# A change to a kernel

A Trainium2 kernel in Tile for eight cores. Each change is traced through the code before it is run; then its result is given, and at the end why.

## The inputs

From the reference program:

~~~python
kernel_name = 'mk_adaln_d1_jaxref_r8_f36996'
_drawn_inputs = setup_float32
def setup_float32(seed: int=0):
    np.random.seed(seed)
    _w = jnp.asarray
    def _L0_attn_setup():
        import jax, jax.numpy as jnp
        import numpy as np
        NH = 16
        key = jax.random.key(0)
        ks = jax.random.split(key, 5)
        B, T, D = (2, 256, 256)
        scale = 0.02
        return {'x': jax.random.normal(ks[0], (B, T, D), dtype=jnp.float32), 'Wq': jax.random.normal(ks[1], (D, D), dtype=jnp.float32) * scale, 'Wk': jax.random.normal(ks[2], (D, D), dtype=jnp.float32) * scale, 'Wv': jax.random.normal(ks[3], (D, D), dtype=jnp.float32) * scale, 'Wo': jax.random.normal(ks[4], (D, D), dtype=jnp.float32) * scale}
    _L0_attn_in = _L0_attn_setup()
    def _L0_ffn_setup():
        import jax, jax.numpy as jnp
        import numpy as np
        TOP_K = 2
        key = jax.random.key(0)
        ks = jax.random.split(key, 5)
        B, S, D, F, E = (2, 128, 256, 512, 8)
        scale_in = 1.0 / np.sqrt(D)
        scale_f = 1.0 / np.sqrt(F)
        return {'hidden_states': jax.random.normal(ks[0], (B, S, D), dtype=jnp.float32), 'gate_w': jax.random.normal(ks[1], (D, E), dtype=jnp.float32) * scale_in, 'w1': jax.random.normal(ks[2], (E, D, F), dtype=jnp.float32) * scale_in, 'w3': jax.random.normal(ks[3], (E, D, F), dtype=jnp.float32) * scale_in, 'w2': jax.random.normal(ks[4], (E, F, D), dtype=jnp.float32) * scale_f}
    _L0_ffn_in = _L0_ffn_setup()
    _L0_c = _w((lambda *s: np.random.randn(*s).astype(np.float32) * 0.05)(4, 256))
    _L0_wmod = _w((lambda *s: np.random.randn(*s).astype(np.float32) * 0.05)(256, 6 * 256) * 256 ** (-0.5))
    _d = {'L0_attn_x': _L0_attn_in['x'], 'L0_attn_Wq': _L0_attn_in['Wq'], 'L0_attn_Wk': _L0_attn_in['Wk'], 'L0_attn_Wv': _L0_attn_in['Wv'], 'L0_attn_Wo': _L0_attn_in['Wo'], 'L0_ffn_gate_w': _L0_ffn_in['gate_w'], 'L0_ffn_w1': _L0_ffn_in['w1'], 'L0_ffn_w3': _L0_ffn_in['w3'], 'L0_ffn_w2': _L0_ffn_in['w2'], 'L0_c': _L0_c, 'L0_wmod': _L0_wmod}
    _x0 = _d['L0_attn_x']
    _d['L0_attn_x'] = jax.random.normal(jax.random.fold_in(jax.random.key(0), 1), (4, 512, 256), dtype=_x0.dtype)
    del _x0
    return _d
def setup_float32(seed=0):
    import zlib
    import numpy as np
    out = dict(_drawn_inputs(seed))
    spreads = {}
    factors = {'L0_attn_Wq': 8.0, 'L0_attn_Wk': 8.0, 'L0_attn_Wv': 8.0, 'L0_attn_Wo': 8.0}
    for name, (base, spread) in spreads.items():
        noise = np.random.default_rng([zlib.crc32(name.encode()), seed]).standard_normal(out[name].shape)
        drawn = base * np.exp(spread * noise) if base else spread * noise
        out[name] = jnp.asarray(drawn.astype(out[name].dtype))
    for name, factor in factors.items():
        out[name] = (out[name] * factor).astype(out[name].dtype)
    return out
def setup_inputs():
    return {k: jnp.asarray(v).astype(jnp.bfloat16) for k, v in setup_float32(0).items()}
~~~

## The kernel

This version passes the check below. Lines that stand in the diff are not repeated here, as marked.

~~~python
import numpy as np
import ml_dtypes
import concourse.bass as bass
from concourse import mybir
F32 = mybir.dt.float32
BF16 = mybir.dt.bfloat16
ACT = mybir.ActivationFunctionType
ALU = mybir.AluOpType
AX = mybir.AxisListType
NE = 8
def input_shard_spec():
    return {
        "L0_attn_x": (("core_a", "core_b"), None, None),
        "L0_c": (("core_a", "core_b"), None),
    }
def kernel(tc, ins, outs):
    nc = tc.nc
    x, c = ins["L0_attn_x"], ins["L0_c"]
    wq, wk, wv, wo = (ins["L0_attn_W" + n] for n in "qkvo")
    gw, w1, w3, w2 = (ins["L0_ffn_" + n] for n in ("gate_w", "w1", "w3", "w2"))
    wmod = ins["L0_wmod"]
    out = outs[0]
    p = np.arange(128)
    k32 = np.arange(32)
    cb = np.zeros((128, 456), np.float32)
    cb[:, 0:128] = np.eye(128)
    cb[:, 128:136] = np.arange(8)[None, :]
# ... lines 28 to 41 stand in the diff
        cf[h, :, 0] = 0.25 * even
        cf[h, :, 1] = 0.25 * (1 - even)
        cf[h, :, 2] = h
        cf[h, :, 3] = 1 - h
        cf[h, :, 4] = -30000.0 * (1 - h)
        cf[h, :, 5] = -30000.0 * h
    cft = nc.inline_tensor(cf.reshape(256, 6), name="const_f")
    pid = nc.sync.partition_id()
    h = nc.sync.snap(pid % 2)
# ... lines 51 to 66 stand in the diff
        wm = sb.tile([128, 2, 1536], BF16, name="wm")
        gws = sb.tile([128, 2, 8], BF16, name="gws")
        xr = x[0]
# ... lines 70 to 87 stand in the diff
            b = sb.tile([128, 2, 512], BF16, name=f"w3_{e}")
            d = sb.tile([128, 4, 256], BF16, name=f"w2_{e}")
            nc.sync.dma_start(out=a[:], in_=w1[e].rearrange("(k p) f -> p k f", p=128))
            nc.sync.dma_start(out=b[:], in_=w3[e].rearrange("(k p) f -> p k f", p=128))
            nc.sync.dma_start(out=d[:], in_=w2[e].rearrange("(k p) f -> p k f", p=128))
            w1s.append(a); w3s.append(b); w2s.append(d)
        ident = cbs[:, 0:128]
# ... lines 95 to 100 stand in the diff
        nc.vector.tensor_scalar(th[:], th[:], 0.5, 0.5, ALU.mult, ALU.add)
        nc.vector.tensor_tensor(sc[:], th[:], cT[:], ALU.mult)
        modp = pb([128, 12])
        mod = sb.tile([128, 12], F32, name="mod")
        def mod_cols(js):
            for j in js:
                for k in range(2):
                    nc.tensor.matmul(modp[:, j:j + 1], lhsT=wm[:, k, j * 128:(j + 1) * 128],
                                     rhs=sc[:, k:k + 1], start=(k == 0), stop=(k == 1))
        mod_cols(range(4))
        nc.vector.tensor_copy(mod[:, 0:2], modp[:, 0:2])
        nc.vector.tensor_scalar(mod[:, 2:4], modp[:, 2:4], 1.0, None, ALU.add)
        wT = sb.tile([128, 4, 2, 256], BF16, name="wT")
        def wtrans(w, src):
            t = pb([128, 2, 256], BF16)
            for k in range(2):
# ... lines 117 to 123 stand in the diff
        mhalf = sb.tile([128, 4], F32, name="mhalf")
        nc.gpsimd.memset(mhalf[:], -0.5)
        xn = sb.tile([128, 4, 256], BF16, name="xn")
        hT = sb.tile([128, 2, 512], BF16, name="hT")
        def rstd(dst, var, n):
            t = wkp.tile([128, n], F32, name="rt", tag=f"rt{n}")
            nc.vector.tensor_scalar(t[:], var, 1e-5, None, ALU.add)
            nc.gpsimd.tensor_tensor(dst, t[:], mhalf[:, 0:n], ALU.pow)
        for i in range(4):
            nc.vector.bn_stats(st[:, i, :], xb[:, i, :])
            nc.vector.bn_aggr(mv[:, i, :], st[:, i, :])
# ... lines 135 to 150 stand in the diff
        Vx = sb.tile([128, 2, 272], BF16, name="Vx")
        nc.gpsimd.memset(Va[:], 1.0)
# ... lines 153 to 263 stand in the diff
            nc.vector.tensor_tensor(mm[:, 2], mpd[:, cc, :, 1, :], mpa[:, cc], ALU.max)
            nc.vector.scalar_tensor_tensor(mm[:, 0], mpx[:, cc], cfs[:, 4:5], mpd[:, cc, :, 0, :], ALU.add, ALU.max)
            nc.vector.scalar_tensor_tensor(f(mm[:, 1]), f(mpx[:, cc]), cfs[:, 5:6], f(mm[:, 2]), ALU.add, ALU.max)
            nc.vector.tensor_scalar(f(mm[:, 2]), f(mm[:, 0]), cfs[:, 2:3], None, ALU.mult)
            nc.vector.scalar_tensor_tensor(f(mm[:, 2]), f(mm[:, 1]), cfs[:, 3:4], f(mm[:, 2]), ALU.mult, ALU.add)
            nc.vector.tensor_copy(mt[:, cc, :, :, 0:2], mm[:])
            t = pb([128, 3, 128], BF16)
# ... lines 271 to 337 stand in the diff
        def norm(cc):
            den = wkp.tile([128, 16], F32, name="den", tag="den")
            Ov = Os[cc][:].rearrange("p (s h d) -> p s h d", s=2, h=8)
            dv = den[:].rearrange("p (s h) -> p s h", s=2)
            nc.vector.reciprocal(dv, Ov[:, :, :, 16])
            for sl in range(2):
                nc.vector.tensor_tensor(zz[:, sl, cc * 128:(cc + 1) * 128].rearrange("p (h d) -> p h d", h=8),
                                        Ov[:, sl, :, 0:16], dv[:, sl].unsqueeze(2).to_broadcast([128, 8, 16]), ALU.mult)
        Vf = [Va[:, i].rearrange("p h d -> p (h d)") for i in range(4)]
        x2 = sb.tile([128, 2, 256], F32, name="x2")
        mine = sb.tile([128, 2, 256], BF16, name="mine")
        def finish_attn(s):
            z = zz[:, s]
            zT = wkp.tile([128, 2, 128], BF16, name="zT", tag="zT")
            t = pb([128, 2, 128], BF16)
            for k in range(2):
                nc.tensor.transpose(t[:, k, :], z[:, k * 128:(k + 1) * 128], ident)
            nc.vector.tensor_copy(zT[:], t[:])
            ap = pb([128, 256])
            for k in range(2):
                nc.tensor.matmul(ap[:], lhsT=zT[:, k, :], rhs=wT[:, 3, k, :], start=(k == 0), stop=(k == 1))
            nc.vector.tensor_tensor(x2[:, s, :], ap[:], xb[:, 2 * s, :], ALU.add)
        def ln2_gate(s):
            st2 = wkp.tile([128, 6], F32, name="st2", tag="st2")
            mv2 = wkp.tile([128, 2], F32, name="mv2", tag="mv2")
            rs2 = wkp.tile([128, 1], F32, name="rs2", tag="rs2")
            xn2 = wkp.tile([128, 256], BF16, name="xn2", tag="xn2")
            h2 = wkp.tile([128, 2, 128], BF16, name="h2", tag="h2")
            nc.vector.bn_stats(st2[:], x2[:, s, :])
            nc.vector.bn_aggr(mv2[:], st2[:])
            rstd(rs2[:], mv2[:, 1:2], 1)
            nc.vector.tensor_scalar(xn2[:], x2[:, s, :], mv2[:, 0:1], rs2[:], ALU.subtract, ALU.mult)
            t = pb([128, 2, 128], BF16)
            for k in range(2):
                nc.tensor.transpose(t[:, k, :], xn2[:, k * 128:(k + 1) * 128], ident)
            for k in range(2):
                nc.vector.tensor_scalar(h2[:, k, :], t[:, k, :], mod[:, 8 + k:9 + k], mod[:, 6 + k:7 + k],
                                        ALU.mult, ALU.add)
            lp = pb([128, 8])
            for k in range(2):
                nc.tensor.matmul(lp[:], lhsT=h2[:, k, :], rhs=gws[:, k, :], start=(k == 0), stop=(k == 1))
            lg = wkp.tile([128, 8], F32, name="lg", tag="lg")
            m8 = wkp.tile([128, 8], F32, name="m8", tag="m8")
            i8 = wkp.tile([128, 8], mybir.dt.uint32, name="i8", tag="i8")
            i8f = wkp.tile([128, 8], F32, name="i8f", tag="i8f")
            ex = wkp.tile([128, 8], F32, name="ex", tag="ex")
            dn = wkp.tile([128, 8], F32, name="dn", tag="dn")
            sm = wkp.tile([128, 1], F32, name="sm", tag="sm")
            nm = wkp.tile([128, 1], F32, name="nm", tag="nm")
            oh = wkp.tile([128, 2, 8], BF16, name="oh", tag="oh")
            sel = wkp.tile([128, 8], BF16, name="sel", tag="sel")
            posm = wkp.tile([128, 8], BF16, name="posm", tag="posm")
            cmb = wkp.tile([128, 8], BF16, name="cmb", tag="cmb")
            G = wkp.tile([128, 8, 64], BF16, name="G", tag="G", bufs=2)
            GW = wkp.tile([128, 8, 64], BF16, name="GW", tag="GW", bufs=2)
            nc.vector.tensor_copy(lg[:], lp[:])
            nc.vector.max(m8[:], lg[:])
            nc.vector.max_index(i8[:], m8[:], lg[:])
            nc.vector.tensor_copy(i8f[:], i8[:])
            for j in range(2):
                nc.vector.tensor_scalar(oh[:, j], iota8, i8f[:, j:j + 1], None, ALU.is_equal)
            nc.vector.tensor_tensor(sel[:], oh[:, 0], oh[:, 1], ALU.add)
            pp = pb([128, 8])
            nc.tensor.matmul(pp[:], lhsT=before, rhs=sel[:], start=True, stop=True)
            nc.vector.scalar_tensor_tensor(posm[:], pp[:], 1.0, sel[:], ALU.add, ALU.mult)
            nc.vector.tensor_tensor(G[:], iota64.unsqueeze(1).to_broadcast([128, 8, 64]),
                                    posm[:].unsqueeze(2).to_broadcast([128, 8, 64]), ALU.is_equal)
            nc.vector.tensor_scalar(nm[:], m8[:, 0:1], -0.5, None, ALU.mult)
            nc.scalar.activation(ex[:], m8[:], ACT.Tanh, bias=nm[:], scale=0.5)
            nc.vector.tensor_scalar(dn[:], ex[:], -1.0, 1.0, ALU.mult, ALU.add)
            nc.vector.reciprocal(dn[:], dn[:])
            nc.vector.scalar_tensor_tensor(ex[:], ex[:], 1.0, dn[:], ALU.add, ALU.mult)
            nc.vector.tensor_reduce(sm[:], ex[:], AX.X, ALU.add)
            nc.vector.reciprocal(sm[:], sm[:])
            nc.vector.tensor_scalar(ex[:, 0:2], ex[:, 0:2], sm[:], None, ALU.mult)
            nc.vector.tensor_scalar(cmb[:], oh[:, 0], ex[:, 0:1], None, ALU.mult)
            nc.vector.scalar_tensor_tensor(cmb[:], oh[:, 1], ex[:, 1:2], cmb[:], ALU.mult, ALU.add)
            nc.gpsimd.tensor_tensor(GW[:], G[:], cmb[:].unsqueeze(2).to_broadcast([128, 8, 64]), ALU.mult)
            return xn2, G, GW
        def ffn(s, xn2, G, GW):
            X = wkp.tile([128, 2, 512], BF16, name="X", tag="X", bufs=2)
# ... lines 419 to 429 stand in the diff
            nc.vector.tensor_copy(GT[:], gt[:])
            hids = []
            ys = []
            def down(pr):
                yp = pb([128, 256])
                for f in range(4):
                    for i in range(2):
# ... lines 437 to 458 stand in the diff
            down(3)
            acc = pb([128, 256])
# ... lines 461 to 494 stand in the diff
        r1 = ln2_gate(1)
        ffn(0, *r0)
        ffn(1, *r1)
        every = sb.tile([128, 8, 512], BF16, name="every")
        with tc.collective(replica_groups=[list(range(8))], shared_outs=[every[:]], sems=1) as cc:
            (recv,) = cc.sems
            cc.remote_dma_broadcast_einops(every[:], mine[:].rearrange("p s d -> p (s d)"), remote_sem=recv,
                                           repeat="R p f -> S p R f")
            cc.wait_inc(recv, 16, acquire=[every[:]])
        ev = every[:].rearrange("p (b h) (s d) -> p b h s d", h=2, s=2)
        for hh in range(2):
            for s in range(2):
                r0 = hh * 128 if s == 0 else (3 - hh) * 128
                nc.sync.dma_start(out=out[:, r0:r0 + 128, :].rearrange("b p d -> p b d"), in_=ev[:, :, hh, s, :])
~~~

## The check

Each version is built for the chip and then run in the instruction-level simulator with its race detector on. The run must end, and the outputs must be finite and agree with the reference within bounds. A version can fail by a data race, a semaphore race, a deadlock, NaN or inf, wrong values, a read of memory that it has not written, or a refusal by the build. The simulator fills memory that was never written with NaN and refuses most reads of bytes that still belong to an earlier tile. Tile gives a tile its slot at its first write; tiles of one tag take their slots in the order in which the code first writes them, while other ready work may be reordered; a deadlock over slots is found when the kernel is built.

## Change 1, to the kernel above

~~~diff
--- before.py
+++ after.py
@@ -28,14 +28,19 @@
     cb[:, 136:264] = (p[:, None] < p[None, :])
     cb[:, 264:328] = np.arange(1, 65)[None, :]
     cbt = nc.inline_tensor(cb.astype(ml_dtypes.bfloat16), name="const_bf")
-    ce = np.zeros((32, 14, 128), np.float32)
+    ce = np.zeros((32, 11, 128), np.float32)
     for g in range(4):
         ce[:, g, :] = (p[None, :] == 32 * g + k32[:, None])
-        ce[:, 4 + g, :] = np.where(p[None, :] > 32 * g + k32[:, None], -30000.0, 0.0)
-        ce[:, 8 + g, :] = np.where(p[None, :] < 32 * g + k32[:, None], -30000.0, 0.0)
-    ce[0, 12, :] = -1.0
-    ce[1, 13, :] = -1.0
-    cet = nc.inline_tensor(np.tile(ce.reshape(32, 14 * 128), (4, 1)).astype(ml_dtypes.bfloat16), name="const_mask")
+        ce[g, 4, :] = (p // 32 == g)
+        ce[g, 5, :] = np.where(p >= 32 * (g + 1), -30000.0, 0.0)
+    ce[:, 6, 0:32] = np.where(k32[None, :] > k32[:, None], -30000.0, 0.0)
+    ce[:, 6, 32:64] = np.where(k32[None, :] < k32[:, None], -30000.0, 0.0)
+    for par in range(2):
+        ce[par, 7 + par, :] = -1.0
+        ce[par, 9 + par, :] = -1.0
+        for g in range(1, 4):
+            ce[2 + g, 9 + par, :] = (p // 32 == g)
+    cet = nc.inline_tensor(np.tile(ce.reshape(32, 11 * 128), (4, 1)).astype(ml_dtypes.bfloat16), name="const_mask")
     cf = np.zeros((2, 128, 6), np.float32)
     even = ((p // 16) % 2 == 0).astype(np.float32)
     for h in range(2):
@@ -51,16 +56,16 @@
     with (
         tc.sbuf_pool(name="sb", bufs=1) as sb,
         tc.sbuf_pool(name="wk", bufs=3) as wkp,
-        tc.psum_pool(name="psA", bufs=3) as psA,
+        tc.psum_pool(name="psA", bufs=6) as psA,
         tc.psum_pool(name="psB", bufs=2) as psB,
     ):
-        def pa(dt=F32, n=1024):
+        def pa(dt=F32, n=512):
             return psA.tile([128, n], dt, name="pa", tag="a")
         def pb(shape, dt=F32):
             return psB.tile(shape, dt, name="pb", tag="b")
         xb = sb.tile([128, 4, 256], BF16, name="xb")
         cbs = sb.tile([128, 456], BF16, name="cbs")
-        ces = sb.tile([128, 14, 128], BF16, name="ces")
+        ces = sb.tile([128, 11, 128], BF16, name="ces")
         cfs = sb.tile([128, 6], F32, name="cfs")
         wn = sb.tile([128, 4, 2, 256], BF16, name="wn")
         cT = sb.tile([128, 2], BF16, name="cT")
@@ -70,18 +75,18 @@
         offs = [h * 128, (1 - h) * 128, (3 - h) * 128, (2 - 2 * h) * 128]
         for i in range(4):
             nc.sync.dma_start(out=xb[:, i, :], in_=xr[bass.ds(offs[i], 128), :])
-        nc.gpsimd.dma_start(out=cT[:], in_=c[0, :].rearrange("(k p) -> p k", p=128))
-        nc.scalar.dma_start(out=cbs[:], in_=cbt[:, :])
+        wmr = wmod.rearrange("(k p) n -> p k n", p=128)
+        nc.scalar.dma_start(out=cT[:], in_=c[0, :].rearrange("(k p) -> p k", p=128))
         nc.scalar.dma_start(out=wn[:, 1], in_=wk.rearrange("(k p) i -> p k i", p=128))
         nc.scalar.dma_start(out=wn[:, 0], in_=wq.rearrange("(k p) i -> p k i", p=128))
+        nc.gpsimd.dma_start(out=cbs[:], in_=cbt[:, :])
+        nc.scalar.dma_start(out=wm[:, :, 0:512], in_=wmr[:, :, 0:512])
         nc.sync.dma_start(out=cfs[:], in_=cft[bass.ds(h * 128, 128), :])
-        wmr = wmod.rearrange("(k p) n -> p k n", p=128)
-        nc.scalar.dma_start(out=wm[:, :, 0:512], in_=wmr[:, :, 0:512])
-        nc.scalar.dma_start(out=wn[:, 2], in_=wv.rearrange("(k p) i -> p k i", p=128))
-        nc.scalar.dma_start(out=wn[:, 3], in_=wo.rearrange("(k p) i -> p k i", p=128))
+        nc.sync.dma_start(out=ces[:].rearrange("p a b -> p (a b)"), in_=cet[:, :])
+        nc.sync.dma_start(out=wn[:, 2], in_=wv.rearrange("(k p) i -> p k i", p=128))
+        nc.gpsimd.dma_start(out=gws[:], in_=gw.rearrange("(k p) e -> p k e", p=128))
         nc.sync.dma_start(out=wm[:, :, 512:1536], in_=wmr[:, :, 512:1536])
-        nc.scalar.dma_start(out=ces[:].rearrange("p a b -> p (a b)"), in_=cet[:, :])
-        nc.gpsimd.dma_start(out=gws[:], in_=gw.rearrange("(k p) e -> p k e", p=128))
+        nc.sync.dma_start(out=wn[:, 3], in_=wo.rearrange("(k p) i -> p k i", p=128))
         w1s, w3s, w2s = [], [], []
         for e in range(NE):
             a = sb.tile([128, 2, 512], BF16, name=f"w1_{e}")
@@ -95,6 +100,9 @@
         iota8 = cbs[:, 128:136]
         before = cbs[:, 136:264]
         iota64 = cbs[:, 264:328]
+        warm = sb.tile([128, 1], F32, name="warm")
+        nc.gpsimd.memset(warm[:], 0.0)
+        nc.scalar.activation(warm[:], warm[:], ACT.Tanh)
         th = sb.tile([128, 2], F32, name="th")
         sc = sb.tile([128, 2], BF16, name="sc")
         nc.scalar.activation(th[:], cT[:], ACT.Tanh, scale=0.5)
@@ -117,7 +125,7 @@
                 for oc in range(2):
                     nc.tensor.transpose(t[:, k, oc * 128:(oc + 1) * 128],
                                         src[:, oc, k * 128:(k + 1) * 128], ident)
-            nc.vector.tensor_copy(wT[:, w], t[:])
+            nc.scalar.copy(wT[:, w], t[:])
         st = sb.tile([128, 4, 6], F32, name="st")
         mv = sb.tile([128, 4, 2], F32, name="mv")
         rs = sb.tile([128, 4], F32, name="rs")
@@ -135,16 +143,20 @@
         for w in (1, 0):
             wtrans(w, wn[:, w])
         rstd(rs[:], mv[:, :, 1], 4)
-        tp = pa(BF16).rearrange("p (k t) -> p k t", k=2)
+        nmr = sb.tile([128, 4], F32, name="nmr")
+        nc.vector.scalar_tensor_tensor(nmr[:], mv[:, :, 0], -1.0, rs[:], ALU.mult, ALU.mult)
+        tps = [pa(BF16, 512) for _ in range(2)]
         for i in range(4):
-            nc.vector.tensor_scalar(xn[:, i, :], xb[:, i, :], mv[:, i, 0:1], rs[:, i:i + 1],
-                                    ALU.subtract, ALU.mult)
-            for k in range(2):
-                nc.tensor.transpose(tp[:, k, i * 128:(i + 1) * 128], xn[:, i, k * 128:(k + 1) * 128], ident)
-        for k in range(2):
-            nc.vector.tensor_scalar(hT[:, k, :], tp[:, k, :], mod[:, 2 + k:3 + k], mod[:, k:k + 1],
-                                    ALU.mult, ALU.add)
-        wtrans(2, wn[:, 2])
+            if i % 2 == 0:
+                nc.vector.tensor_scalar(xn[:, i, :], xb[:, i, :], mv[:, i, 0:1], rs[:, i:i + 1],
+                                        ALU.subtract, ALU.mult)
+            else:
+                nc.scalar.activation(xn[:, i, :], xb[:, i, :], ACT.Identity, scale=rs[:, i:i + 1],
+                                     bias=nmr[:, i:i + 1])
+            for k in range(2):
+                nc.tensor.transpose(tps[k][:, i * 128:(i + 1) * 128], xn[:, i, k * 128:(k + 1) * 128], ident)
+        nc.vector.tensor_scalar(hT[:, 0, :], tps[0][:], mod[:, 2:3], mod[:, 0:1], ALU.mult, ALU.add)
+        nc.scalar.activation(hT[:, 1, :], tps[1][:], ACT.Identity, scale=mod[:, 3:4], bias=mod[:, 1:2])
         KT = sb.tile([128, 2, 512], BF16, name="KT")
         Qm = sb.tile([128, 2, 2, 3, 128], BF16, name="Qm")
         Va = sb.tile([128, 4, 16, 17], BF16, name="Va")
@@ -153,111 +165,164 @@
         mt = sb.tile([128, 2, 3, 4, 32], BF16, name="mt")
         mT = sb.tile([128, 2, 3, 128], BF16, name="mT")
         nc.gpsimd.memset(mt[:], 0.0)
-        for cc in range(2):
-            kq = pa()
-            kp = kq[:, 0:512]
-            qp = kq[:, 512:768].rearrange("p (s t) -> p s t", s=2)
-            for k in range(2):
-                nc.tensor.matmul(kp, lhsT=wT[:, 1, k, cc * 128:(cc + 1) * 128], rhs=hT[:, k, :],
-                                 start=(k == 0), stop=(k == 1))
+        for g in range(1, 4):
+            nc.gpsimd.memset(mt[0:32 * g, :, :, :, 2 + g], -30000.0)
+        def qkproj(cc):
+            kp = pa()
+            qp = pa()[:, 0:256].rearrange("p (s t) -> p s t", s=2)
             for k in range(2):
                 nc.tensor.matmul(qp, lhsT=wT[:, 0, k, cc * 128:(cc + 1) * 128],
                                  rhs=hT[:, k, :].rearrange("p (a b t) -> p a b t", a=2, b=2)[:, :, 0],
                                  start=(k == 0), stop=(k == 1))
-            nc.scalar.copy(KT[:, cc], kp)
-            for par in range(2):
-                nc.vector.tensor_scalar(Qm[:, par, cc, 0:2, :], qp, cfs[:, par:par + 1], None, ALU.mult)
+            nc.vector.tensor_scalar(Qm[:, 0, cc, 0:2, :], qp, cfs[:, 0:1], None, ALU.mult)
+            nc.scalar.activation(Qm[:, 1, cc, 0:2, :], qp, ACT.Copy, scale=cfs[:, 1:2])
+            for k in range(2):
+                nc.tensor.matmul(kp[:], lhsT=wT[:, 1, k, cc * 128:(cc + 1) * 128], rhs=hT[:, k, :],
+                                 start=(k == 0), stop=(k == 1))
+            nc.scalar.copy(KT[:, cc], kp[:])
             Qc = Qm[:, :, cc]
-            nc.vector.tensor_scalar(Qc[:, :, 2], Qc[:, :, 0], cfs[:, 2:3], None, ALU.mult)
+            nc.gpsimd.tensor_scalar(Qc[:, :, 2], Qc[:, :, 0], cfs[:, 2:3], None, ALU.mult)
             nc.vector.scalar_tensor_tensor(Qc[:, :, 2], Qc[:, :, 1], cfs[:, 3:4], Qc[:, :, 2], ALU.mult, ALU.add)
         def vproj():
-            vp = pa().rearrange("p (b o) -> p b o", b=4)
-            for i in range(4):
-                for k in range(2):
-                    nc.tensor.matmul(vp[:, i, :], lhsT=hT[:, k, i * 128:(i + 1) * 128], rhs=wT[:, 2, k, :],
-                                     start=(k == 0), stop=(k == 1))
-            nc.scalar.copy(Va[:, :, :, 0:16], vp.rearrange("p b (h d) -> p b h d", h=16))
+            wtrans(2, wn[:, 2])
+            for b2 in range(2):
+                vp = pa().rearrange("p (b o) -> p b o", b=2)
+                for i in range(2):
+                    for k in range(2):
+                        t0 = (2 * b2 + i) * 128
+                        nc.tensor.matmul(vp[:, i, :], lhsT=hT[:, k, t0:t0 + 128], rhs=wT[:, 2, k, :],
+                                         start=(k == 0), stop=(k == 1), skip_group_check=True)
+                nc.scalar.copy(Va[:, 2 * b2:2 * b2 + 2, :, 0:16], vp.rearrange("p b (h d) -> p b h d", h=16))
             for sl in range(2):
                 nc.gpsimd.tensor_scalar(Vx[:, sl, :], Va[:, 3].rearrange("p h d -> p (h d)"),
                                         cfs[:, 2 + sl:3 + sl], None, ALU.mult)
-        modp2 = pb([128, 12])
-        for j in range(4, 10):
-            for k in range(2):
-                nc.tensor.matmul(modp2[:, j:j + 1], lhsT=wm[:, k, j * 128:(j + 1) * 128],
-                                 rhs=sc[:, k:k + 1], start=(k == 0), stop=(k == 1))
-        nc.vector.tensor_copy(mod[:, 6:8], modp2[:, 6:8])
-        nc.vector.tensor_scalar(mod[:, 8:10], modp2[:, 8:10], 1.0, None, ALU.add)
         def clamp(dst, src, shape, nm):
             m = sb.tile(shape, F32, name=nm + "m")
             s = sb.tile(shape, F32, name=nm + "s")
             nc.vector.tensor_scalar(m[:], src, -0.25, -1.0, ALU.min, ALU.mult)
             nc.vector.scalar_tensor_tensor(m[:], src, 0.25, m[:], ALU.max, ALU.max)
-            nc.vector.tensor_scalar(s[:], src, 0.0, 2.0, ALU.is_ge, ALU.mult)
-            nc.vector.scalar_tensor_tensor(dst, s[:], -1.0, m[:], ALU.add, ALU.mult)
+            nc.gpsimd.tensor_scalar(s[:], src, 0.0, 2.0, ALU.is_ge, ALU.mult)
+            nc.gpsimd.tensor_scalar(s[:], s[:], -1.0, None, ALU.add)
+            nc.gpsimd.tensor_tensor(dst, s[:], m[:], ALU.mult)
         ga = sb.tile([128, 2], F32, name="ga")
-        clamp(ga[:], modp2[:, 4:6], [128, 2], "ga")
+        gb = sb.tile([128, 256], F32, name="gb")
         wog = sb.tile([128, 2, 256], BF16, name="wog")
-        for oc in range(2):
-            nc.vector.tensor_scalar(wog[:, oc, :], wn[:, 3, oc, :], ga[:, oc:oc + 1], None, ALU.mult)
-        wtrans(3, wog[:])
         scb = sb.tile([128, 2, 128], BF16, name="scb")
-        nc.vector.tensor_copy(scb[:], sc[:].unsqueeze(2).to_broadcast([128, 2, 128]))
-        gbp = pb([128, 256])
-        for k in range(2):
-            nc.tensor.matmul(gbp[:], lhsT=scb[:, k, :], rhs=wm[:, k, 1280:1536], start=(k == 0), stop=(k == 1))
-        gb = sb.tile([128, 256], F32, name="gb")
-        clamp(gb[:], gbp[:], [128, 256], "gb")
+        def mod_rest():
+            modp2 = pb([128, 12])
+            for j in range(4, 10):
+                for k in range(2):
+                    nc.tensor.matmul(modp2[:, j:j + 1], lhsT=wm[:, k, j * 128:(j + 1) * 128],
+                                     rhs=sc[:, k:k + 1], start=(k == 0), stop=(k == 1))
+            mr = sb.tile([128, 6], F32, name="mr")
+            nc.scalar.copy(mr[:], modp2[:, 4:10])
+            nc.gpsimd.tensor_copy(mod[:, 6:8], mr[:, 2:4])
+            nc.gpsimd.tensor_scalar(mod[:, 8:10], mr[:, 4:6], 1.0, None, ALU.add)
+            clamp(ga[:], mr[:, 0:2], [128, 2], "ga")
+            for oc in range(2):
+                nc.gpsimd.tensor_scalar(wog[:, oc, :], wn[:, 3, oc, :], ga[:, oc:oc + 1], None, ALU.mult)
+            wtrans(3, wog[:])
+            nc.gpsimd.tensor_copy(scb[:], sc[:].unsqueeze(2).to_broadcast([128, 2, 128]))
+            gbp = pb([128, 256])
+            for k in range(2):
+                nc.tensor.matmul(gbp[:], lhsT=scb[:, k, :], rhs=wm[:, k, 1280:1536], start=(k == 0), stop=(k == 1))
+            gbs = sb.tile([128, 256], F32, name="gbraw")
+            nc.scalar.copy(gbs[:], gbp[:])
+            clamp(gb[:], gbs[:], [128, 256], "gb")
         mpa = sb.tile([128, 2, 4, 2], F32, name="mpa")
         mpd = sb.tile([128, 2, 4, 2, 2], F32, name="mpd")
         mpx = sb.tile([128, 2, 4, 2], F32, name="mpx")
         def kblk(r0, cc, kb, n=1):
             return KT[r0:r0 + 32, cc, kb * 128:(kb + n) * 128]
-        def two():
-            return [pa().rearrange("p (j n) -> p j n", j=2) for _ in range(2)]
-        def masks(ss, pass2):
-            for i, g in enumerate((3, 2, 1, 0) if pass2 else range(4)):
-                lo, hi = (0, 32 * g + 32) if pass2 else (32 * g, 128)
-                for rg in range(4):
+        def mmt(r0, o, l, r, st, sp):
+            return lambda: nc.tensor.matmul(o, lhsT=l, rhs=r, start=st, stop=sp, tile_position=(r0, 0),
+                                            skip_group_check=True)
+        def p1(kind, cc, rp):
+            mm = []
+            rgs = (2 * rp, 2 * rp + 1)
+            bk = {rg: pa() for rg in rgs}
+            def score(rg, par, c0, c1, slot, kb, st, sp):
+                r0 = 32 * rg
+                mm.append(mmt(r0, bk[rg][:, c0:c1], Qm[r0:r0 + 32, par, cc, slot, :],
+                              KT[r0:r0 + 32, cc, kb * 128:kb * 128 + c1 - c0], st, sp))
+            if kind == "a":
+                for par in range(2):
+                    for rg in rgs:
+                        score(rg, par, par * 256, par * 256 + 256, 1, 0, par == 0, True)
+            elif kind == "x":
+                for par in range(2):
+                    for rg in rgs:
+                        score(rg, par, par * 128, par * 128 + 128, 2, 3, par == 0, True)
+            else:
+                for rg in rgs:
                     r0 = 32 * rg
-                    o = ss[rg // 2][:, rg % 2].rearrange("p (c t) -> p c t", c=4)[:, :, lo:hi]
-                    m = ces[r0:r0 + 32, (8 if pass2 else 4) + g, lo:hi]
-                    nc.tensor.matmul(o, lhsT=ces[r0:r0 + 32, g, :], rhs=m.unsqueeze(1).to_broadcast([32, 4, hi - lo]),
-                                     start=(i == 0), stop=False, tile_position=(r0, 0), skip_group_check=True)
-        def p1a(cc):
-            ss = two()
+                    mm.append(mmt(r0, bk[rg][:].rearrange("p (c t) -> p c t", c=4), ces[r0:r0 + 32, 4, :],
+                                  ces[r0:r0 + 32, 5, :].unsqueeze(1).to_broadcast([32, 4, 128]), True, False))
+                for g in range(4):
+                    for rg in rgs:
+                        r0 = 32 * rg
+                        o = bk[rg][:].rearrange("p (c t) -> p c t", c=4)[:, :, 32 * g:32 * g + 32]
+                        mm.append(mmt(r0, o, ces[r0:r0 + 32, g, :],
+                                      ces[r0:r0 + 32, 6, 0:32].unsqueeze(1).to_broadcast([32, 4, 32]), False, False))
+                for sl in range(2):
+                    for par in range(2):
+                        for rg in rgs:
+                            c0 = (sl * 2 + par) * 128
+                            score(rg, par, c0, c0 + 128, sl, 2 * sl, False, True)
+            def fin():
+                for rg in rgs:
+                    if kind == "a":
+                        d, n, q = mpa[:, cc, rg], 512, 2
+                    elif kind == "x":
+                        d, n, q = mpx[:, cc, rg], 256, 2
+                    else:
+                        d, n, q = mpd[:, cc, rg].rearrange("p a b -> p (a b)"), 512, 4
+                    nc.vector.tensor_reduce(d, bk[rg][:, 0:n].rearrange("p (q s) -> p q s", q=q), AX.X, ALU.max)
+            return mm, fin
+        Ps = {}
+        def p2(kind, cc, rp):
+            mm = []
+            rgs = (2 * rp, 2 * rp + 1)
+            bk = {rg: pa() for rg in rgs}
+            nb = 1 if kind == "x" else 2
+            for b2 in range(nb):
+                for rg in rgs:
+                    r0 = 32 * rg
+                    kb, sl = {"a": (b2, 1), "x": (3, 2), "d": (2 * b2, b2)}[kind]
+                    mm.append(mmt(r0, bk[rg][:, b2 * 256:b2 * 256 + 256], KT[r0:r0 + 32, cc, kb * 128:kb * 128 + 128],
+                                  Qm[r0:r0 + 32, :, cc, sl, :], b2 == 0, False))
+            if kind == "d":
+                for g in range(4):
+                    for rg in rgs:
+                        r0 = 32 * rg
+                        o = bk[rg][:].rearrange("p (c t) -> p c t", c=4)[:, :, 32 * g:32 * g + 32]
+                        mm.append(mmt(r0, o, ces[r0:r0 + 32, g, :],
+                                      ces[r0:r0 + 32, 6, 32:64].unsqueeze(1).to_broadcast([32, 4, 32]), False, False))
             for par in range(2):
-                for rg in range(4):
+                for rg in rgs:
                     r0 = 32 * rg
-                    nc.tensor.matmul(ss[rg // 2][:, rg % 2, par * 256:(par + 1) * 256],
-                                     lhsT=Qm[r0:r0 + 32, par, cc, 1, :], rhs=kblk(r0, cc, 0, 2),
-                                     start=(par == 0), stop=True, tile_position=(r0, 0), skip_group_check=True)
-            for i in range(2):
-                nc.vector.tensor_reduce(mpa[:, cc, 2 * i:2 * i + 2], ss[i].rearrange("p j (q s) -> p j q s", q=2),
-                                        AX.X, ALU.max)
-        def p1d(cc):
-            ss = two()
-            masks(ss, False)
-            for sl in range(2):
-                for par in range(2):
-                    for rg in range(4):
-                        r0 = 32 * rg
-                        nc.tensor.matmul(ss[rg // 2][:, rg % 2, (sl * 2 + par) * 128:(sl * 2 + par + 1) * 128],
-                                         lhsT=Qm[r0:r0 + 32, par, cc, sl, :], rhs=kblk(r0, cc, 2 * sl),
-                                         start=False, stop=True, tile_position=(r0, 0), skip_group_check=True)
-            for i in range(2):
-                nc.vector.tensor_reduce(mpd[:, cc, 2 * i:2 * i + 2].rearrange("p a b c -> p a (b c)"),
-                                        ss[i].rearrange("p j (q s) -> p j q s", q=4), AX.X, ALU.max)
-        def p1x(cc):
-            ss = two()
-            for par in range(2):
-                for rg in range(4):
-                    r0 = 32 * rg
-                    nc.tensor.matmul(ss[rg // 2][:, rg % 2, par * 128:(par + 1) * 128],
-                                     lhsT=Qm[r0:r0 + 32, par, cc, 2, :], rhs=kblk(r0, cc, 3),
-                                     start=(par == 0), stop=True, tile_position=(r0, 0), skip_group_check=True)
-            for i in range(2):
-                nc.vector.tensor_reduce(mpx[:, cc, 2 * i:2 * i + 2],
-                                        ss[i][:, :, 0:256].rearrange("p j (q s) -> p j q s", q=2), AX.X, ALU.max)
+                    o = bk[rg][:, 0:nb * 256].rearrange("p (a b t) -> p a b t", a=nb, b=2)[:, :, par]
+                    if kind == "d":
+                        l, r = ces[r0:r0 + 32, 9 + par, :], mT[r0:r0 + 32, cc, 0:2, :]
+                    elif kind == "a":
+                        l, r = ces[r0:r0 + 32, 7 + par, :], mT[r0:r0 + 32, cc, 1, :].unsqueeze(1).to_broadcast([32, 2, 128])
+                    else:
+                        l, r = ces[r0:r0 + 32, 7 + par, :], mT[r0:r0 + 32, cc, 2:3, :]
+                    mm.append(mmt(r0, o, l, r, False, True))
+            def fin():
+                for rg in rgs:
+                    P = wkp.tile([128, nb * 256], BF16, name="P" + kind, tag="P" + kind, bufs=8)
+                    nc.scalar.activation(P[:], bk[rg][:, 0:nb * 256], ACT.Exp)
+                    Ps[kind, cc, rg] = P
+            return mm, fin
+        def run(*units):
+            n = max(len(u[0]) for u in units)
+            for i in range(n):
+                for u in units:
+                    for m in u[0][i * len(u[0]) // n:(i + 1) * len(u[0]) // n]:
+                        m()
+            for u in units:
+                u[1]()
         def combine(cc):
             mm = wkp.tile([128, 3, 4, 2], F32, name="mm", tag="mm")
             f = lambda t: t.rearrange("p a b -> p (a b)")
@@ -271,67 +336,14 @@
             for sl in range(3):
                 nc.tensor.transpose(t[:, sl], mt[:, cc, sl].rearrange("p g x -> p (g x)"), ident)
             nc.scalar.copy(mT[:, cc], t[:])
-        def exps(ss, n, tag):
-            Ps = []
-            for s in ss:
-                P = wkp.tile([128, 2, n], BF16, name="P" + tag, tag="P" + tag, bufs=4)
-                nc.scalar.activation(P[:], s[:, :, 0:n], ACT.Exp)
-                Ps.append(P)
-            return Ps
-        def p2a(cc):
-            ss = two()
-            for kb in range(2):
-                for rg in range(4):
-                    r0 = 32 * rg
-                    nc.tensor.matmul(ss[rg // 2][:, rg % 2, kb * 256:(kb + 1) * 256], lhsT=kblk(r0, cc, kb),
-                                     rhs=Qm[r0:r0 + 32, :, cc, 1, :], start=(kb == 0), stop=False,
-                                     tile_position=(r0, 0), skip_group_check=True)
-            for par in range(2):
-                for rg in range(4):
-                    r0 = 32 * rg
-                    o = ss[rg // 2][:, rg % 2].rearrange("p (a b t) -> p a b t", a=2, b=2)[:, :, par]
-                    nc.tensor.matmul(o, lhsT=ces[r0:r0 + 32, 12 + par, :],
-                                     rhs=mT[r0:r0 + 32, cc, 1, :].unsqueeze(1).to_broadcast([32, 2, 128]),
-                                     start=False, stop=True, tile_position=(r0, 0), skip_group_check=True)
-            return exps(ss, 512, "a")
-        def p2d(cc):
-            ss = two()
-            masks(ss, True)
-            for sl in range(2):
-                for rg in range(4):
-                    r0 = 32 * rg
-                    nc.tensor.matmul(ss[rg // 2][:, rg % 2, sl * 256:(sl + 1) * 256], lhsT=kblk(r0, cc, 2 * sl),
-                                     rhs=Qm[r0:r0 + 32, :, cc, sl, :], start=False, stop=False,
-                                     tile_position=(r0, 0), skip_group_check=True)
-            for par in range(2):
-                for rg in range(4):
-                    r0 = 32 * rg
-                    o = ss[rg // 2][:, rg % 2].rearrange("p (a b t) -> p a b t", a=2, b=2)[:, :, par]
-                    nc.tensor.matmul(o, lhsT=ces[r0:r0 + 32, 12 + par, :], rhs=mT[r0:r0 + 32, cc, 0:2, :],
-                                     start=False, stop=True, tile_position=(r0, 0), skip_group_check=True)
-            return exps(ss, 512, "a")
-        def p2x(cc):
-            ss = two()
-            for rg in range(4):
-                r0 = 32 * rg
-                nc.tensor.matmul(ss[rg // 2][:, rg % 2, 0:256], lhsT=kblk(r0, cc, 3),
-                                 rhs=Qm[r0:r0 + 32, :, cc, 2, :], start=True, stop=False,
-                                 tile_position=(r0, 0), skip_group_check=True)
-            for par in range(2):
-                for rg in range(4):
-                    r0 = 32 * rg
-                    nc.tensor.matmul(ss[rg // 2][:, rg % 2, par * 128:(par + 1) * 128], lhsT=ces[r0:r0 + 32, 12 + par, :],
-                                     rhs=mT[r0:r0 + 32, cc, 2, :], start=False, stop=True,
-                                     tile_position=(r0, 0), skip_group_check=True)
-            return exps(ss, 256, "x")
         Os = {}
-        def pv(Ps, cc, col, sl, V, first, last):
+        def pv(kind, cc, col, sl, V, first, last):
             for rg in range(4):
                 for par in range(2):
                     hd = cc * 8 + rg * 2 + par
                     o = sl * 136 + (rg * 2 + par) * 17
                     n0 = (col * 2 + par) * 128
-                    nc.tensor.matmul(Os[cc][:, o:o + 17], lhsT=Ps[rg // 2][:, rg % 2, n0:n0 + 128],
+                    nc.tensor.matmul(Os[cc][:, o:o + 17], lhsT=Ps[kind, cc, rg][:, n0:n0 + 128],
                                      rhs=V[:, hd * 17:(hd + 1) * 17], start=first and rg == 0 and par == 0,
                                      stop=last, skip_group_check=True)
         zz = sb.tile([128, 2, 256], BF16, name="zz")
@@ -419,11 +431,11 @@
             Gf = G[:].rearrange("p e c -> p (e c)")
             GWf = GW[:].rearrange("p e c -> p (e c)")
             GT = wkp.tile([128, 4, 128], BF16, name="GT", tag="GT", bufs=2)
-            xg = pa().rearrange("p (k n) -> p k n", k=2)
-            for k in range(2):
-                nc.tensor.matmul(xg[:, k], lhsT=xn2[:, k * 128:(k + 1) * 128], rhs=Gf, start=True, stop=True)
-            nc.vector.tensor_scalar(X[:, 0], xg[:, 0], mod[:, 8:9], mod[:, 6:7], ALU.mult, ALU.add)
-            nc.scalar.activation(X[:, 1], xg[:, 1], ACT.Identity, scale=mod[:, 9:10], bias=mod[:, 7:8])
+            xg = [pa() for _ in range(2)]
+            for k in range(2):
+                nc.tensor.matmul(xg[k][:], lhsT=xn2[:, k * 128:(k + 1) * 128], rhs=Gf, start=True, stop=True)
+            nc.vector.tensor_scalar(X[:, 0], xg[0][:], mod[:, 8:9], mod[:, 6:7], ALU.mult, ALU.add)
+            nc.scalar.activation(X[:, 1], xg[1][:], ACT.Identity, scale=mod[:, 9:10], bias=mod[:, 7:8])
             gt = pb([128, 4, 128], BF16)
             for pr in range(4):
                 nc.tensor.transpose(gt[:, pr], GWf[:, pr * 128:(pr + 1) * 128], ident)
@@ -437,22 +449,23 @@
                         nc.tensor.matmul(yp[64 * i:64 * i + 64, :], lhsT=hids[pr][:, i, f, :],
                                          rhs=w2s[2 * pr + i][:, f, :], start=(f == 0), stop=(f == 3),
                                          tile_position=(0, 64 * i), skip_group_check=True)
-                y = wkp.tile([128, 256], BF16, name="y", tag="y", bufs=4)
+                y = wkp.tile([128, 256], BF16, name="y", tag="y", bufs=8)
                 nc.vector.tensor_tensor(y[:], yp[:], gb[:], ALU.mult)
                 ys.append(y)
             for pr in range(4):
-                gu = pa().rearrange("p (e w f c) -> p e w f c", e=2, w=2, f=4)
+                hid = wkp.tile([128, 2, 4, 64], BF16, name="hid", tag="hid", bufs=8)
                 for i in range(2):
                     e = 2 * pr + i
+                    gu = pa().rearrange("p (w f c) -> p w f c", w=2, f=4)
                     for w, ws in ((0, w1s[e]), (1, w3s[e])):
                         for f in range(4):
                             for k in range(2):
-                                nc.tensor.matmul(gu[:, i, w, f], lhsT=ws[:, k, f * 128:(f + 1) * 128],
-                                                 rhs=X[:, k, e * 64:(e + 1) * 64], start=(k == 0), stop=(k == 1))
-                sg = wkp.tile([128, 2, 4, 64], BF16, name="sg", tag="sg")
-                hid = wkp.tile([128, 2, 4, 64], BF16, name="hid", tag="hid")
-                nc.scalar.activation(sg[:], gu[:, :, 0], ACT.Silu)
-                nc.vector.tensor_tensor(hid[:], gu[:, :, 1], sg[:], ALU.mult)
+                                nc.tensor.matmul(gu[:, w, f], lhsT=ws[:, k, f * 128:(f + 1) * 128],
+                                                 rhs=X[:, k, e * 64:(e + 1) * 64], start=(k == 0), stop=(k == 1),
+                                                 skip_group_check=True)
+                    sg = wkp.tile([128, 4, 64], BF16, name="sg", tag="sg", bufs=8)
+                    nc.scalar.activation(sg[:], gu[:, 0], ACT.Silu)
+                    nc.vector.tensor_tensor(hid[:, i], gu[:, 1], sg[:], ALU.mult)
                 hids.append(hid)
                 if pr >= 1:
                     down(pr - 1)
@@ -461,34 +474,40 @@
             for pr in range(4):
                 nc.tensor.matmul(acc[:], lhsT=GT[:, pr], rhs=ys[pr][:], start=(pr == 0), stop=(pr == 3))
             nc.vector.tensor_tensor(mine[:, s, :], acc[:], x2[:, s, :], ALU.add)
-        p1a(0)
-        p1d(0)
-        p1x(0)
+        qkproj(0)
+        run(p1("a", 0, 0), p1("a", 0, 1))
+        qkproj(1)
+        run(p1("d", 0, 0), p1("d", 0, 1))
+        run(p1("x", 0, 0), p1("x", 0, 1))
         vproj()
         combine(0)
-        P = {}
-        p1a(1)
-        P["a0"] = p2a(0)
-        p1d(1)
-        P["d0"] = p2d(0)
-        p1x(1)
-        P["x0"] = p2x(0)
+        run(p1("a", 1, 0), p2("a", 0, 1))
+        run(p1("a", 1, 1), p2("a", 0, 0))
+        run(p1("d", 1, 0), p2("d", 0, 1))
+        Os[0] = pb([128, 272])
+        pv("a", 0, 0, 1, Vf[0], True, False)
+        pv("a", 0, 1, 1, Vf[1], False, False)
+        run(p1("d", 1, 1), p2("d", 0, 0))
+        run(p1("x", 1, 0), p2("x", 0, 1))
+        run(p1("x", 1, 1), p2("x", 0, 0))
         combine(1)
-        def allpv(cc):
-            Os[cc] = pb([128, 272])
-            a, d, xx = P["a%d" % cc], P["d%d" % cc], P["x%d" % cc]
-            pv(a, cc, 0, 1, Vf[0], True, False)
-            pv(a, cc, 1, 1, Vf[1], False, False)
-            pv(d, cc, 0, 0, Vf[0], False, False)
-            pv(d, cc, 1, 1, Vf[2], False, False)
-            pv(xx, cc, 0, 0, Vx[:, 0, :], False, True)
-            pv(xx, cc, 0, 1, Vx[:, 1, :], False, True)
-            norm(cc)
-        P["d1"] = p2d(1)
-        allpv(0)
-        P["x1"] = p2x(1)
-        P["a1"] = p2a(1)
-        allpv(1)
+        pv("d", 0, 0, 0, Vf[0], False, False)
+        pv("d", 0, 1, 1, Vf[2], False, False)
+        pv("x", 0, 0, 0, Vx[:, 0, :], False, True)
+        pv("x", 0, 0, 1, Vx[:, 1, :], False, True)
+        norm(0)
+        mod_rest()
+        run(p2("a", 1, 0), p2("a", 1, 1))
+        run(p2("d", 1, 0), p2("d", 1, 1))
+        run(p2("x", 1, 0), p2("x", 1, 1))
+        Os[1] = pb([128, 272])
+        pv("a", 1, 0, 1, Vf[0], True, False)
+        pv("a", 1, 1, 1, Vf[1], False, False)
+        pv("d", 1, 0, 0, Vf[0], False, False)
+        pv("d", 1, 1, 1, Vf[2], False, False)
+        pv("x", 1, 0, 0, Vx[:, 0, :], False, True)
+        pv("x", 1, 0, 1, Vx[:, 1, :], False, True)
+        norm(1)
         finish_attn(0)
         r0 = ln2_gate(0)
         finish_attn(1)
~~~

### Trace

1. Hunks in order.
 - Constants: `ce` goes from 14 planes to 11, with new mask planes 4, 5, 6, 7/8 and 9/10.
 - Pools: `psA` has 6 slots of 512 F32, and `ces` shrinks.
 - DMA queues are reshuffled.
 - A `warm` Tanh is added, and `wtrans` evacuates on ScalarE.
 - `nmr` and `tps` are new; LN1 and `hT` are split between Vector and Scalar.
 - `mt` gets memsets of -30000 in columns 3..5. `qkproj`, `vproj`, `clamp` on GpSimd and `mod_rest` are rewritten.
 - `p1`, `p2` and `run` replace the six score functions. `Ps` is a dict with tags `Pa`, `Pd`, `Px` at 8 bufs, and `pv` indexes it.
 - FFN: `xg` is two banks, `gu` is per expert, and `sg`, `hid`, `y` have 8 bufs.
 - The main schedule is reordered.

2. PSUM space. `psA` is 6 x 2 KiB = 6 banks. The largest `psB` tile is `[128, 272]` F32 = 1088 B, so 2 banks. The total is 8 of 8. `pa(BF16, 512)` is 1 KiB padded to a bank. It fits.

3. SBUF growth. `Pa`/`Pd`/`Px` are 8+8+4 KiB against 8+4. `hid` is 8 against 3, `sg` 4 against 3, `y` 4 against 2, `gbraw` 1. That is about +17 KiB less 0.75 for `ces`. The large tiles are 48 KiB of expert weights, 6 of `wm`, 8 of `every`, and about 15 for wT, wn, KT, Qm and Va. This stays far below 208 KiB.

4. Does the p1 mask still equal the causal mask? In the first matmul, lhsT plane 4 has row g = 1 for query q in group g, and rhs plane 5 row g = -30000 for t >= 32(g+1). Query 40 (g=1) gets -30000 for t >= 64. Then plane g=1 has a one at q = 32+k, so k=8, and plane 6 cols 0:32 give -30000 for t' > 8, which is key > 40. Keys 41..63 come from there and 64..127 from the first, with no double count. For g=3, plane 5 is all zero (p >= 128). Correct.

5. Does the p2 mask match? `mt[0:32*g, ..., 2+g] = -30000` for g=1..3, and after the transpose `mT` row 32rg+2+g is -30000 for q < 32g. Plane `9+par` has row 2+g = (p//32 == g) and row par = -1. Key 70 (g=2) gets -m_par[q], plus -30000 for q < 64. The diagonal term at k=6 gives -30000 for t < 6 in columns 64..95, so q < 70. Key 70 is masked for exactly q < 70. For kinds "a" and "x", planes 7/8 only hold row par, so rows 3..5 contribute 0 times a finite number.

6. Who writes `mt`? The zero memset comes first, then three GpSimd memsets that each overlap it. All are traced accesses of one tile, and each of the three overlaps the zero memset, so the dependency tracker orders it behind that memset. `combine` writes only `0:2`, disjoint from columns 3..5. The bf16 transpose passes -30000 (rounded) unchanged. The `np.tile(..., (4, 1))` copy gives each row group its own 32 constants, and `ces[...] "p (a b)"` is 1408 columns, matching `cet`.

7. Accumulate bits. In p1 "a", bank `bk[rg]` gets par 0 with start on cols 0:256, then par 1 without start on 256:512. The first start cleared the whole bank, so par 1 overwrites. In "x", par 0 covers 0:128 and par 1 covers 128:256; same. In "d", the start matmul writes all 512 columns and everything later adds. In p2, b2=0 has start and b2=1 overwrites cleared bits. Masks and -m come after both b2 matmuls in list order, and each row group has its own bank. Matmuls start and complete in program order, so the interleave is harmless.

8. Can row tiles collide in a bank? The Trainium skill's PSUM page says two row tiles may not write one bank at the same time. Each `bk[rg] = pa()` is its own tile and bank. Reuse by another row group waits for the release, after the `tensor_reduce` or Exp that depends on all its matmuls. This closes.

9. Does `run` drop or repeat a matmul? Slices are `i*len//n : (i+1)*len//n`. p1 d has 2+8+8 = 18 and p2 d has 4+8+4 = 16, so n = 18. At i=0 the short unit issues 0:0, at i=9 it issues 8:8, and at i=17 it issues 15:16. All are covered once. `mmt` takes its operands as arguments, so the lambdas do not bind late.

10. Shapes. For p2 "x", nb=1: o is [128,1,128] and r is `mT[..., 2:3, :]` = [32,1,128]. For "a" and "d" both are [.,2,128]. The p1 fin for d writes 4 values (sl, par) into `mpd[:, cc, rg]`, matching the columns (sl*2+par)*128 and the `mpd[:, cc, :, 1, :]` read in `combine`. In `pv`, n0 = (col*2+par)*128 matches b2*256 + par*128. For x, col is 0 and the end is 256, the tile's width.

11. `Ps` lifetimes: each tag has 8 slots and 4 rg x 2 cc = 8 tiles, so none is recycled. `pv("a", 0, ...)` comes after p2 a on (0,1) and (0,0); d and x pv come after their pairs. `Vf` is defined before the schedule, and `vproj` with `Vx` precedes every pv.

12. Slot deadlock on tag "b"? `Os[0]` is written, then `combine(1)` takes the other slot and releases it with the ScalarE copy, and `norm(0)` frees `Os[0]`. In `mod_rest`, `modp2`, the wtrans tile and `gbp` each have one evacuation. `Os[1]` comes last. At most two are needed at a time. On tag "a", a paired run needs 4 slots, `qkproj` 2 and `tps` 2; each reader depends on nothing later on that tag. p2 waits on `mT`, whose producers precede it. No cycle.

13. `qkproj`: `qp` is written before `kp`, within 6 slots. The Vector and ScalarE reads of `qp` share a bank, and the bank tracker serialises two engines within one tensor. `ACT.Copy` with `scale=cfs[:, 1:2]` is a pointer scale on ScalarE. Is it legal? The ScalarE pages allow scale as a per-partition pointer whichever table is read, but note that Copy gets its own operand handling. No printed line refuses it, so this is a residual risk. The GpSimd product over `Qc[:, :, 0]` is SBUF only, and its Vector follower is traced.

14. LN1: `nmr` = -mean*rs, so Identity with scale rs and bias nmr gives (x-mean)*rs. `hT[:, 1]` uses mod 3 as scale and mod 1 as bias, matching k=1. `tps[k]` receives all four blocks before either read. The transposes are bf16 with even aligned runs, so each element lands at its address.

15. GpSimd and PSUM: `clamp` now runs GpSimd on `src`. Both calls pass SBUF, `mr[:, 0:2]` and `gbs`, copied by ScalarE. `mr` holds columns 4..9, so 2:4 are mod 6,7 and 4:6 are mod 8,9. (s-1)*m with s in {0,2} is the old formula. Tile names `gam`, `gas`, `gbm`, `gbs`, `gbraw` are distinct. `mod_rest` runs before `finish_attn`, `ln2_gate` and `down` read wT[3], mod 6..9 and `gb`.

16. `vproj`: groups in a bank are sequential, so the second group's start clears only bits and leaves finished data. Tokens t0 = 0,128 then 256,384 land in Va 0:2 and 2:4. FFN `gu` is the same: 8 sequential groups of 64 columns fill 512. Silu reads w=0, the product reads w=1, and `hid[:, i]` is what `down` indexes. `hid` and `y` have 8 slots for 4+4 tiles.

17. DMAs and `warm`: each destination slice is still loaded once. `wmr` is defined before use, and `warm` is memset before its Tanh. Plain copies are legal on all three queues.

18. Weighing: no printed line yields a race, cycle or wrong value. The riskiest new access is the block mask carried through `mT` rows 3..5, closed by `ce[2 + g, 9 + par, :] = (p // 32 == g)` against the memset of `mt[0:32 * g, ..., 2 + g]`. The pointer scale on Copy is the remaining doubt for a build refusal. The forecast is that the version passes.

Verdict before the run: it passes the check (chance of passing: 85 in 100).

### Result

The version passed the check.

## Why change 1 passed

A near version deadlocked:

~~~text
concourse.bass_interp.DeadlockException: Deadlock detected!
Tile gbs_675 (needed by I-678, InstTensorScalarPtr from kernel.py::204) is waiting for a slot of tag 'gbs' (without tag= or offset=, a tile's tag is its name) of pool 'sb' (bufs=1); all of that tag's slots are held by gbs_672.
Tile pb_1158 (needed by I-1159, InstMatmult from kernel.py::449) is waiting for a slot of tag 'b' of pool 'psB' (bufs=2); all of that tag's slots are held by pb_1054, pb_1106.
[cut]
~~~

From that version to this one:

~~~diff
--- before.py
+++ after.py
@@ -227,5 +227,5 @@
             for k in range(2):
                 nc.tensor.matmul(gbp[:], lhsT=scb[:, k, :], rhs=wm[:, k, 1280:1536], start=(k == 0), stop=(k == 1))
-            gbs = sb.tile([128, 256], F32, name="gbs")
+            gbs = sb.tile([128, 256], F32, name="gbraw")
             nc.scalar.copy(gbs[:], gbp[:])
             clamp(gb[:], gbs[:], [128, 256], "gb")
@@ -450,9 +450,9 @@
                                          rhs=w2s[2 * pr + i][:, f, :], start=(f == 0), stop=(f == 3),
                                          tile_position=(0, 64 * i), skip_group_check=True)
-                y = wkp.tile([128, 256], BF16, name="y", tag="y", bufs=4)
+                y = wkp.tile([128, 256], BF16, name="y", tag="y", bufs=8)
                 nc.vector.tensor_tensor(y[:], yp[:], gb[:], ALU.mult)
                 ys.append(y)
             for pr in range(4):
-                hid = wkp.tile([128, 2, 4, 64], BF16, name="hid", tag="hid")
+                hid = wkp.tile([128, 2, 4, 64], BF16, name="hid", tag="hid", bufs=8)
                 for i in range(2):
                     e = 2 * pr + i
@@ -464,5 +464,5 @@
                                                  rhs=X[:, k, e * 64:(e + 1) * 64], start=(k == 0), stop=(k == 1),
                                                  skip_group_check=True)
-                    sg = wkp.tile([128, 4, 64], BF16, name="sg", tag="sg")
+                    sg = wkp.tile([128, 4, 64], BF16, name="sg", tag="sg", bufs=8)
                     nc.scalar.activation(sg[:], gu[:, 0], ACT.Silu)
                     nc.vector.tensor_tensor(hid[:, i], gu[:, 1], sg[:], ALU.mult)
~~~

The easiest place to break is the call `clamp(gb[:], gbs[:], [128, 256], "gb")`. `clamp` creates `s = sb.tile(shape, F32, name=nm + "s")`, so this tile is named `gbs`. Pool `sb` has `bufs=1`. The message states the rule: a tile without `tag=` or `offset=` takes its name as its tag.

The near version also named the raw copy `gbs`. Its slot, held by `gbs_672`, is released only after its last reader. One reader is `nc.gpsimd.tensor_scalar(s[:], src, 0.0, 2.0, ALU.is_ge, ALU.mult)`, which is also the first write of the new `gbs`. That matches `gbs_675`, needed by I-678: the instruction waits for a slot that cannot be freed until it has itself run. `name="gbraw"` gives the raw copy its own slot.

In the old kernel `clamp` read PSUM `gbp` directly, so no SBUF tile shared that name.

The second line of the message likely follows from the first. `gb` is never finished, so `nc.vector.tensor_tensor(y[:], yp[:], gb[:], ALU.mult)` cannot release `yp`, and `pb_1054` and `pb_1106` hold both slots of `b`. The larger `bufs` of `y`, `hid` and `sg` touch neither named tag, though a run with the rename alone is not run. The build stopped there, so the near version gave no program.

On a chip. No chip run of this version is shown, and a pass in the simulator leaves that open.

The trace in hindsight. The forecast was right. Step 15 decided it, by listing "`gam`, `gas`, `gbm`, `gbs`, `gbraw` are distinct", but it did not say that the name is the default tag of a one-slot pool, nor that the reader of `src` is the first writer of `s`. Step 12 is false in "`Os[1]` comes last": `finish_attn`, `ln2_gate` and `ffn` allocate more `pb` tiles after it, `yp` among them. It therefore left out the wait of `yp` on `gb`. Step 18 ranked the mask riskiest, away from the near failure. The counts recounted hold: 8 banks, 18 and 16 matmuls, about 17 KiB of growth. The pass settles step 13's doubt about `ACT.Copy` with a pointer scale for this build and simulator only. No step rested on left-out lines.

To carry over. When a change stages a value in a new tile of a `bufs=1` pool and hands it to a helper that builds tile names from a string, write out every resulting name. A shared default tag deadlocks if the helper's first write of the new tile also reads the old one.
